# Graph attention layer followed by a top-one routed mixture of experts

A Trainium2 kernel in raw Bass, and a series of changes to it. Each change is traced through the code, then its result is given.

The kernel is written in raw engine streams ordered only by semaphores; the numbers below take B = 128, D = 256 and E = 16, so `KT` is 2 and `E * KT` is 32. `phase_a` runs each engine's `slot_fn` once per slot, slot number `it * BODY + k`, and each slot works on several graphs at fixed lags: statistics, normalised `x0`, transposes, matmuls with weights split into high and low parts, attention, residual rows, routing. Routed rows are scattered to `rowbuf` in DRAM; tiles of 128 rows are then loaded back, multiplied by one expert's weights in `expert`, combined in `finish` and scattered to `out`. The early tiles are woven into the graph slots through `woven`, the rest follow through `tailed` and closing loops. Expert weights are staged two experts at a time in `ewr`; ScalarE copies each piece to `ewh`, VectorE subtracts to get `ewl` and counts the piece in `s_ewl`.

## The inputs

The reference program's inputs, by name, type and shape:

~~~text
x: float32 [128, 128, 256]
adj: float32 [128, 128, 128]
L0_gnn_Wv: float32 [256, 256]
L0_gnn_bv: float32 [256]
L0_gnn_aw: float32 [512, 1]
L0_gnn_ab: float32 [1]
L0_gnn_Wk: float32 [3, 256, 256]
L0_gnn_bk: float32 [3, 256]
L0_ffn_switch_w: float32 [16, 256]
L0_ffn_switch_b: float32 [16]
L0_ffn_expert_w: float32 [16, 256, 256]
L0_ffn_expert_b: float32 [16, 256]
~~~

## The kernel

This version passes the check below. Parts that the changes do not touch are left out, as marked.

~~~python
from contextlib import ExitStack
import concourse.bass as bass
from concourse import mybir
P = 128
ALU = mybir.AluOpType
ACT = mybir.ActivationFunctionType
F32 = mybir.dt.float32
F32R = mybir.dt.float32r
BF16 = mybir.dt.bfloat16
U32 = mybir.dt.uint32
I32 = mybir.dt.int32
AX_X = mybir.AxisListType.X
EPS = 1e-5
ROW_EPS = 1e-12
SLOPE = 0.2
CAPACITY_FACTOR = 1.2
BODY = 16
G = 4
FILL_AT = 1
NOWHERE = 1.0e6
LAG_X1 = 2
LAG_XFT = 3
LAG_ROUTE = 7
LAG_OUT = 10
LEAD_STATS = 7
LEAD_X0 = 2
LEAD_XT = 1
FIRST_STEP = 4
LAG_TILE = 16
REST = 2
def graph_then_experts(nc, x, adj, WvT, bv, aw, ab, Wk, bk, swT, sb_, ewT, eb, out):
    B, N, D = x.shape
    KT = D // P
    E = swT.shape[1]
    TOK = B * N
    CAP = int(CAPACITY_FACTOR * TOK / E)
    TILES = P * E
    TOP = E * CAP + E - 1
    ROWS = E * (P + CAP)
    TILE_U = E * P
    ROW = D + 4
    NMR, RSTD, PROB, TOKEN = D, D + 1, D + 2, D + 3
    NV = 4
    W0C = D + NV
    PASSES = B // BODY
    RB, RI, RY = 4, 8, 8
    EPP = 2
    NB = BODY // G
    NG = B // G
    WOVEN = B + 1 - FIRST_STEP * G - LAG_TILE
    STEPPED = (NG - FIRST_STEP) * G
    LASTS = 2 * E - 1
    NT = STEPPED + LASTS
    assert N == P and Wk.shape[0] == 3 and B % BODY == 0 and G == 4
    rowbuf = nc.dram_tensor("rowbuf", [ROWS, ROW], F32, kind="Internal").ap()
    parts = nc.dram_tensor("parts", [2, E, D], F32R, kind="Internal").ap()
    with ExitStack() as ctx:
        def sb(name, shape, dt=F32):
            return ctx.enter_context(nc.sbuf_tensor(name, shape, dt))
        def psum(name):
            return ctx.enter_context(nc.psum_tensor(name, [P, 512], F32))
        def sem(name):
            return ctx.enter_context(nc.semaphore(name))
# ... lines 64 to 91 left out
        w12l = sb("w12l", [P, KT, 2 * D], F32R)
        lent_w = sb("lent_w", [P, KT * W0C])
        w0r = lent_w[:].rearrange("p (t d) -> p t d", t=KT)
        w0h = sb("w0h", [P, KT, W0C], F32R)
        w0l = sb("w0l", [P, KT, W0C], F32R)
        lent_b = sb("lent_b", [P, 3 * D])
        bkr = lent_b[0:2, :].rearrange("p (k d) -> p k d", k=3)
        bks = sb("bks", [2, 2, D])
        bkh = sb("bkh", [P, D], F32R)
        bkl = sb("bkl", [2, D], F32R)
        ebr = sb("ebr", [E, D])
        ebh = sb("ebh", [E, D], F32R)
        ebl = sb("ebl", [E, D], F32R)
        ebp = sb("ebp", [P, E * D], F32R)
        ewr = sb("ewr", [P, EPP, KT, D])
        ewh = sb("ewh", [P, E, KT, D], F32R)
# ... lines 108 to 176 left out
        stop = sb("stop", [P, LASTS])
        over = sb("over", [P, LASTS])
        mask = sb("mask", [P, LASTS])
        p16 = sb("p16", [P, 1])
        d_v = sem("d_v")
        d_w = sem("d_w")
        d_bkh = sem("d_bkh")
        d_eb = sem("d_eb")
        d_ebp = sem("d_ebp")
        s_eb = sem("s_eb")
        s_ebz = sem("s_ebz")
        d_ew = [sem(f"d_ew{q}") for q in range(EPP)]
        d_x = [sem(f"d_x{q}") for q in range(NB)]
# ... lines 190 to 257 left out
        block = ctx.enter_context(nc.Block())
        def phase_a(eng, slot_fn, first, last):
            def run(it, lo, hi):
                for k in range(lo, hi):
                    slot_fn(it, k)
            run(0, first, BODY)
            for it in range(1, PASSES - 1):
                run(it, 0, BODY)
            run(PASSES - 1, 0, BODY + last)
        def valid(it, rel):
            return not isinstance(it, int) or 0 <= it * BODY + rel < B
        def ge(eng, s, value):
            if not isinstance(value, int) or value > 0:
                eng.wait_ge(s, value)
        def alone(eng):
            eng.sem_inc(s_passed, 1)
        def bat(it, rel):
            return it * NB + rel // G
        def xr(i):
            return 2 + i % 2 if i < WOVEN else i % RB
        def before_in(i):
            return max((j for j in range(max(0, i - RB), i) if xr(j) == xr(i)), default=-1)
        def step_of(i):
            return min(i // G, STEPPED // G) + 1
        def woven(it, k):
            i = it * BODY + k - FIRST_STEP * G - LAG_TILE
            return i if 0 <= i < WOVEN else None
        def tailed(it, k):
            i = it * BODY + k - (B + 1 + REST) + WOVEN
            return i if i >= WOVEN else None
        fill = rin[:, RI - 1, :]
        ewh_f = ewh[:].rearrange("p e t f -> p (e t f)")
        ewl_f = ewl[:].rearrange("p e t f -> p (e t f)")
        ewr_f = ewr[:].rearrange("p e t f -> p (e t f)")
        EW = KT * D
        def piece_at(it, k):
            m = it * BODY + k - 1
            return m if 0 <= m < E * KT else None
        def piece(w, m):
            return w[:, m * D:(m + 1) * D]
        def staged(m):
            return ewr_f[:, m % (EPP * KT) * D:(m % (EPP * KT) + 1) * D]
        @block.sync
        def _(sp):
# ... lines 302 to 304 left out
            def load(c, q):
                sp.dma_start(xin[:, q * G:(q + 1) * G, :], xd[c]).then_inc(d_x[q], 16)
                sp.dma_start(ain[:, q * G:(q + 1) * G, :], ad[c]).then_inc(d_a[q], 16)
            def load_expert(e):
                if e >= EPP:
                    sp.wait_ge(s_ewl, (e - EPP + 1) * KT)
                sp.dma_start(ewr[:, e % EPP], ewT[e].rearrange("(t p) f -> p t f", p=P)).then_inc(d_ew[e % EPP], 16)
            sp.dma_start(xin[:, 0:G, :], xd[0]).then_inc(d_x[0], 16)
            sp.dma_start(wvt, WvT.rearrange("(t p) d -> p t d", p=P)).then_inc(d_v, 16)
            sp.dma_start(awt[:], aw.rearrange("p (h t) -> p h t", h=2)).then_inc(d_v, 16)
            sp.dma_start(bvt[:], bv).then_inc(d_v, 16)
            sp.dma_start(abt[:], ab.rearrange("(a o) -> a o", a=1).to_broadcast([P, 1])).then_inc(d_v, 16)
            for r in range(2):
                sp.dma_start(bkr[r:r + 1, :, :], bk.rearrange("(a k) d -> a k d", a=1)).then_inc(d_w, 16)
            for kt in range(KT):
                ks = slice(kt * P, (kt + 1) * P)
                sp.dma_start(w12r[:, kt, 0:D], Wk[2, ks, :]).then_inc(d_w, 16)
                sp.dma_start(w12r[:, kt, D:2 * D], Wk[1, ks, :]).then_inc(d_w, 16)
                sp.dma_start(w0r[:, kt, 0:D], Wk[0, ks, :]).then_inc(d_w, 16)
            sp.dma_start(xin[:, G:2 * G, :], xd[1]).then_inc(d_x[1], 16)
            sp.dma_start(ain[:, 0:G, :], ad[0]).then_inc(d_a[0], 16)
            sp.dma_start(swb[:], sb_.rearrange("(a o) -> a o", a=1).to_broadcast([P, E])).then_inc(d_w, 16)
            sp.dma_start(sw[:], swT.rearrange("(t p) e -> p t e", p=P)).then_inc(d_w, 16)
            sp.dma_start(ain[:, G:2 * G, :], ad[1]).then_inc(d_a[1], 16)
            sp.dma_start(ebr[:], eb).then_inc(d_eb, 16)
            sp.wait_ge(s_vc, KT + 4)
            sp.dma_start(bkh[1:2, :].bitcast(F32), bkl[0:1, :].bitcast(F32)).then_inc(d_bkh, 16)
            load(2, 2)
            load_expert(0)
            for q in range(3, NB):
                load(q, q)
            load_expert(1)
            sp.wait_ge(s_eb, 2)
# ... lines 338 to 342 left out
            def store(c):
                sp.wait_ge(s_odw, (c + 1) * G)
                par = c % 2
                sp.dma_start(outd[c], od[:, par * G:(par + 1) * G, :]).then_inc(d_out[par], 16)
            def load_tile(i):
                if i >= RI:
                    sp.wait_ge(b_fin, i - RI + 1)
                first = sp.value_load(tab_row[0:1, i:i + 1], min_val=0, max_val=TOP)
                sp.dma_start(rin[:, i % RI, :], rowbuf[bass.ds(first, P, E), :]).then_inc(d_row[i % RI], 16)
            def load_step(c):
                sp.wait_ge(d_scat[c % NB], 16 * G * (c // NB + 1))
                if c == FIRST_STEP:
                    sp.wait_ge(d_fill, 16)
# ... lines 356 to 359 left out
            for c in range(NG + 3):
# ... lines 361 to 366 left out
                if c + NB < NG:
                    sp.wait_ge(s_x1, (c + 1) * G)
                    load(c + NB, c % NB)
                if 2 * c + 4 < E:
# ... lines 371 to 381 left out
        def _(pool):
            pool.memset(fill, 0.0).then_inc(s_pc, 1)
            pool.wait_ge(s_pc, 1)
            pool.memset(rin[:, RI - 1, TOKEN:ROW], NOWHERE).then_inc(s_fill, 1)
            pool.memset(onesf[:], 1.0).then_inc(s_pc, 1)
            pool.memset(steps_bf[:], float(E)).then_inc(s_pc, 1)
            pool.memset(mhalf[:], -0.5).then_inc(s_pc, 1)
            pool.memset(cvec[:], 0.0).then_inc(s_pc, 1)
            pool.memset(w0r[:, :, D:W0C], 0.0).then_inc(s_pc, 1)
            pool.memset(two_ones[:].bitcast(F32), 0.0).then_inc(s_pc, 1)
            pool.memset(bkh[:].bitcast(F32), 0.0).then_inc(s_pc, 1)
            pool.wait_ge(s_pc, 8)
            pool.memset(two_ones[0:2, :].bitcast(F32), 1.0).then_inc(s_pc, 1)
            pool.affine_select(ident[:], onesf[:], pattern=[[1, P]], compare_op=ALU.is_equal, fill=0.0,
                               base=0, channel_multiplier=-1).then_inc(s_pc, 1)
            pool.affine_select(before_bf[:], steps_bf[:], pattern=[[1, P]], compare_op=ALU.is_gt, fill=0.0,
                               base=0, channel_multiplier=-1).then_inc(s_pc, 1)
            pool.iota(rev[:], pattern=[[0, G], [-1, E]], base=E, channel_multiplier=0,
                      allow_small_or_imprecise_dtypes=True).then_inc(s_pc, 1)
            pool.iota(pos[:, 1, G * E:(G + 1) * E], pattern=[[1, E]], base=0, channel_multiplier=0,
                      allow_small_or_imprecise_dtypes=True).then_inc(s_pc, 1)
            pool.iota(rows[:, 0:G, TOKEN], pattern=[[P, G]], base=0, channel_multiplier=1,
                      allow_small_or_imprecise_dtypes=True).then_inc(s_tok, 1)
            def slot_fn(it, k):
                g = k + LEAD_X0
                if valid(it, g):
                    q = g // G % 2
                    if g % G == 0:
                        pool.wait_ge(s_ve1, bat(it, g) + 1)
                        pool.tensor_tensor(r1[:, q, :], ve1[:, q, :], mhalf[:], ALU.pow).then_inc(s_r1, 1)
                        pool.wait_ge(s_r1, bat(it, g) + 1)
                    ge(pool, s_x0t, it * BODY + g - 1)
                    alone(pool)
                    pool.tensor_scalar(x0[:, g % 2, :], xin[:, g % BODY, :], nm1[:, q, g % G:g % G + 1],
                                       r1[:, q, g % G:g % G + 1], ALU.add, ALU.mult).then_inc(s_x0, 1)
                i = woven(it, k - 1)
                if i is not None:
                    scatter(i)
                g = k - LAG_X1 - G
                if g % G == 0 and valid(it, g):
                    r = g % BODY
                    pool.wait_ge(s_ve2, bat(it, g) + 1)
                    pool.tensor_tensor(rows[:, r:r + G, RSTD], ve2[:, g // G % 2, :], mhalf[:],
                                       ALU.pow).then_inc(s_r2, 1)
                g = k - LAG_OUT
                if valid(it, g):
                    r = g % BODY
                    b2 = g // G % 2
                    i = b2 * G + g % G
                    if it * BODY + g == 0:
                        pool.wait_ge(d_fill, 16)
                        alone(pool)
                    if g % G == 0:
                        pool.wait_ge(s_slot, bat(it, g) + 1)
                        if not (isinstance(it, int) and it == 0 and g == 0):
                            pool.wait_ge(s_tok, bat(it, g))
                            alone(pool)
                            rp = (r - G) % BODY
                            pool.tensor_scalar(rows[:, r:r + G, TOKEN], rows[:, rp:rp + G, TOKEN],
                                               float(G * P), None, ALU.add).then_inc(s_tok, 1)
                        pool.wait_ge(s_tok, bat(it, g) + 1)
                        alone(pool)
                    pool.indirect_dma_start(
                        out=rowbuf, out_offset=bass.IndirectOffsetOnAxis(ap=idx[:, i:i + 1], axis=0),
                        in_=rows[:, r, :], in_offset=None, bounds_check=last_row, oob_is_err=False,
                    ).then_inc(d_scat[r // G], 16)
                if it * BODY + k > B:
                    i = tailed(it, k)
                    if i is not None and i > WOVEN:
                        scatter(i - 1)
            def scatter(i):
                c = min(i // G + FIRST_STEP, NG - 1)
                if i % G == 0 and i <= STEPPED - G:
                    if i == 0:
                        for b in range(c):
                            pool.wait_ge(d_out[b % 2], 16 * (b // 2 + 1))
                    pool.wait_ge(d_out[c % 2], 16 * (c // 2 + 1))
                pool.wait_ge(b_fin, i + 1)
                pool.indirect_dma_start(
                    out=out.rearrange("g n d -> (g n) d"),
                    out_offset=bass.IndirectOffsetOnAxis(ap=tok[:, i % RY:i % RY + 1], axis=0),
                    in_=yo[:, i % RY, :], in_offset=None, bounds_check=top_row, oob_is_err=False,
                ).then_inc(b_sc[i % RY], 16)
            pool.iota(done[:], pattern=[[1, E]], base=0, channel_multiplier=0,
                      allow_small_or_imprecise_dtypes=True).then_inc(s_tk, 1)
            pool.iota(most[:], pattern=[[1, E]], base=E * CAP, channel_multiplier=0,
                      allow_small_or_imprecise_dtypes=True).then_inc(s_tk, 1)
            pool.iota(nth[:], pattern=[[TILE_U, LASTS]], base=0, channel_multiplier=0,
                      allow_small_or_imprecise_dtypes=True).then_inc(s_tk, 1)
            pool.iota(p16[:], pattern=[[0, 1]], base=0, channel_multiplier=E,
                      allow_small_or_imprecise_dtypes=True).then_inc(s_tk, 1)
            pool.memset(ones_e[:], 1.0).then_inc(s_tk, 1)
            pool.memset(full[:], 0).then_inc(s_tk, 1)
# ... lines 475 to 477 left out
            pool.wait_ge(s_tk, 9)
            pool.iota(step_u[:, :, E - 1], pattern=[[TILE_U, LASTS]], base=TILE_U, channel_multiplier=0,
                      allow_small_or_imprecise_dtypes=True).then_inc(s_tk, 1)
            last_row = pool.to_reg(ROWS - 1)
            top_row = pool.to_reg(TOK - 1)
            pool.memset(ebp[:].bitcast(F32), 0.0).then_inc(s_ebz, 1)
            pool.wait_ge(s_pc, 13)
            phase_a(pool, slot_fn, -LEAD_X0, LAG_OUT)
            for i in range(WOVEN + LAG_OUT - REST - 2, NT):
                scatter(i)
        @block.scalar
        def _(act):
            act.wait_ge(s_fill, 1)
            act.wait_ge(d_w, 16 * (3 * KT + 4))
            act.copy(w12h[:], w12r).then_inc(s_wh, 1)
            def slot_fn(it, k):
                g = k + LEAD_XT
                gx = k - LAG_XFT
                if it == 0 and k == FILL_AT:
                    act.dma_start(rowbuf[0:E * P].rearrange("(p o) r -> p o r", o=E),
                                  fill.rearrange("p (o r) -> p o r", o=1).to_broadcast([P, E, ROW])).then_inc(d_fill, 16)
                if valid(it, g):
                    act.wait_ge(s_x0t, it * BODY + g + 1)
# ... lines 501 to 505 left out
                if valid(it, g):
                    act.wait_ge(s_tt, it * BODY + g + 1)
                    act.copy(tt[:, g % 2, :], ps_t[:, P:2 * P]).then_inc(s_tte, 1)
                go = k - LAG_OUT
                if valid(it, go):
                    b2 = go // G % 2
                    j = go % G
                    if j == 0:
                        act.wait_ge(s_slot, bat(it, go) + 1)
                        ge(act, d_out[b2], 16 * 2 * it + 16 * ((go // G - b2) // 2))
                    act.activation(od[:, b2 * G + j, :], rows[:, go % BODY, 0:D], ACT.Identity,
                                   bias=oc[:, b2, j:j + 1], scale=oa[:, b2, j:j + 1]).then_inc(s_odw, 1)
                if valid(it, g):
                    act.wait_ge(s_tz2, it * BODY + g + 1)
                    act.copy(z1[:, g % 2, :], ps_z12[g % 2][:, D:2 * D]).then_inc(s_z1, 1)
                i = woven(it, k)
                if i is not None:
# ... lines 523 to 533 left out
                if g % G == 0 and valid(it, g):
                    q = g // G % 2
                    act.wait_ge(s_mv2, it * BODY + g + G)
                    act.mul(nm2[:, q, :], mv2[:, q * G:(q + 1) * G, 0], -1.0)
                    act.add(ve2[:, q, :], mv2[:, q * G:(q + 1) * G, 1], EPS).then_inc(s_ve2, 1)
                g = k + LEAD_STATS - G
                if g % G == 0 and valid(it, g):
                    q = g // G % 2
                    act.wait_ge(s_mv1, it * BODY + g + G)
                    act.mul(nm1[:, q, :], mv1[:, q * G:(q + 1) * G, 0], -1.0)
                    act.add(ve1[:, q, :], mv1[:, q * G:(q + 1) * G, 1], EPS).then_inc(s_ve1, 1)
                g = k - LAG_ROUTE
                if g % G == 0 and valid(it, g):
                    act.wait_ge(s_df, bat(it, g) + 1)
                    act.activation(ex[:], df[:], ACT.Exp).then_inc(s_ex, 1)
                m = piece_at(it, k + 1)
                if m is not None:
                    act.wait_ge(d_ew[m // KT % EPP], 16 * (m // KT // EPP + 1))
                    act.copy(piece(ewh_f, m), staged(m)).then_inc(s_ewh, 1)
                i = woven(it, k + 1)
                if i is not None:
                    norm(i)
                if it * BODY + k == B + 1:
# ... lines 557 to 571 left out
            def high(i):
                act.wait_ge(b_xt, i + 1)
                src = ps_tile if i < WOVEN else ps_bx[i % 3]
                act.copy(xth[:, xr(i), :], src[:, 0:D]).then_inc(b_hi, 1)
            def tile(i):
                if i + 2 < NT:
                    high(i + 2)
                if i + 3 < NT:
                    norm(i + 3)
# ... lines 581 to 584 left out
        def _(dve):
            vc = [0]
            def link(ins):
                vc[0] += 1
                ins.then_inc(s_vc, 1)
                dve.wait_ge(s_vc, vc[0])
            def set_up():
                dve.wait_ge(d_w, 16 * (3 * KT + 4))
                link(dve.tensor_tensor(bks[:, 0, :], bkr[:, 0, :], bkr[:, 1, :], ALU.add))
                link(dve.tensor_tensor(bks[:, 1, :], bks[:, 0, :], bkr[:, 2, :], ALU.add))
                link(dve.tensor_copy(bkh[0:2, :], bks[:, 1, :]))
                link(dve.tensor_tensor(bkl[:], bks[:, 1, :], bkh[0:2, :].bitcast(F32), ALU.subtract))
                dve.wait_ge(s_wh, 1)
                link(dve.tensor_tensor(w12l[:], w12r, w12h[:].bitcast(F32), ALU.subtract))
                dve.wait_ge(s_pe0, 1)
                for kt in range(KT):
                    dve.tensor_copy(w0r[:, kt, D:D + 2], ps_set[:, 2 * kt:2 * kt + 2])
                link(dve.tensor_copy(cjs[:], ps_set[:, 2 * KT:2 * KT + 2]))
                link(dve.tensor_scalar(w0r[:, :, D + 2], w0r[:, :, D + 1], SLOPE, None, ALU.mult))
                link(dve.tensor_copy(w0h[:], w0r))
                link(dve.tensor_tensor(w0l[:], w0r, w0h[:].bitcast(F32), ALU.subtract))
                link(dve.tensor_tensor(csum[:, 0:1], cjs[:, 0:1], cjs[:, 1:2], ALU.add))
                link(dve.tensor_tensor(cvec[:, 1:2], csum[:, 0:1], abt[:], ALU.add))
                link(dve.tensor_scalar(cvec[:, 2:3], cvec[:, 1:2], SLOPE, None, ALU.mult))
            def expert_biases(it, k):
# ... lines 610 to 612 left out
                if isinstance(it, int) and it == 0 and k == 1:
                    dve.wait_ge(s_eb, 1)
                    dve.tensor_tensor(ebl[:], ebr[:], ebh[:].bitcast(F32), ALU.subtract).then_inc(s_eb, 1)
            def slot_fn(it, k):
                def n(rel):
                    return it * BODY + rel + 1
                def step(lag):
                    c, rest = divmod(it * BODY + k - lag, G)
                    return c if rest == 0 and FIRST_STEP <= c < NG - 1 else None
# ... lines 622 to 625 left out
                routes = gr % G == 0 and valid(it, gr)
                places = gp % G == 0 and valid(it, gp)
                gf = gp - 1
                completes = gf % G == 0 and valid(it, gf)
                g = k - LAG_X1
                if valid(it, g):
                    r = g % BODY
                    dve.wait_ge(s_tz1, n(g))
                    if g % G == 0:
                        ge(dve, d_scat[r // G], it * 16 * G + 16 * G * (g // BODY))
                        ge(dve, s_odw, it * BODY + g - BODY + G)
                    dve.scalar_tensor_tensor(rows[:, r, 0:D], ps_z0[g % 2][:, 0:D], 0.0, xin[:, r, :],
                                             ALU.max, ALU.add).then_inc(s_x1, 1)
                i = woven(it, k - 1)
                if i is not None:
                    finish(i)
                if routes:
                    scaled_logits(it, gr)
                if places:
                    sum_probs(it, gp)
                if completes:
                    norm_field(it, gf)
                g = k + LEAD_XT
                if valid(it, g):
# ... lines 650 to 652 left out
                    dve.tensor_tensor(xtl[:, g % 2, :], ps_xt[:, 0:D], xth[:, g % 2, :].bitcast(F32),
                                      ALU.subtract).then_inc(s_x0l, 1)
                if counts is not None:
                    backlog(counts)
# ... lines 657 to 671 left out
                if valid(it, g):
                    dve.wait_ge(s_x1, n(g))
                    dve.bn_stats(st2[:, g % 2, :], rows[:, g % BODY, 0:D]).then_inc(s_st2, 1)
                if routes:
                    top_logit(it, gr)
# ... lines 677 to 679 left out
                if valid(it, g):
                    dve.wait_ge(s_z0, n(g))
                    dve.tensor_tensor(svs[:, g % 2, :], ps_z0[g % 2][:, D:W0C], cvec[:], ALU.add).then_inc(s_sv, 1)
                if counts is not None:
                    running(counts)
# ... lines 685 to 712 left out
                if valid(it, g):
                    if g % G == 0:
                        dve.wait_ge(d_x[g % BODY // G], 16 * it + 16 * (g // BODY) + 16)
                    dve.bn_stats(st1[:, g % 2, :], xin[:, g % BODY, :]).then_inc(s_st1, 1)
                if counts is not None:
                    rises(counts)
                i = woven(it, k)
                if i is not None:
                    low(i)
                m = piece_at(it, k)
                if m is not None:
                    dve.wait_ge(s_ewh, m + 1)
                    dve.tensor_tensor(piece(ewl_f, m), staged(m), piece(ewh_f, m).bitcast(F32),
                                      ALU.subtract).then_inc(s_ewl, 1)
                if counts is not None:
                    steps(counts)
                if routes:
# ... lines 730 to 732 left out
                if valid(it, g):
                    dve.wait_ge(s_e, n(g))
                    dve.tensor_tensor(em[:, c, :], e1[:, c, :], e2[:, c, :], ALU.max).then_inc(s_em, 1)
                if routes:
                    one_hot(it, gr)
                if places:
                    positions(it, gp)
                if valid(it, g):
# ... lines 741 to 743 left out
                    dve.tensor_tensor_reduce(al[:, c, :], ain[:, g % BODY, :], em[:, c, :], 1.0, ROW_EPS,
                                             ALU.mult, ALU.add, rs[:, c:c + 1]).then_inc(s_al, 1)
                if places:
                    own_positions(it, gp)
# ... lines 748 to 767 left out
            NRO = 11
            def over_experts(v):
                return v.rearrange("p (g o) -> p g o", o=1).to_broadcast([P, G, E])
            def per_expert(v):
                return v.rearrange("p (g e) -> p g e", e=E)
            def centred():
                dve.wait_ge(s_sws, 1)
                dve.scalar_tensor_tensor(
                    swc[:], ps_log[:, 2 * G * E:2 * G * E + E].rearrange("p (o e) -> p o e", o=1)
                    .to_broadcast([P, KT, E]), -1.0 / D, sw[:], ALU.mult, ALU.add).then_inc(s_swc, 1)
            def scaled_logits(it, g):
                b = bat(it, g)
                r = g % BODY
                dve.wait_ge(s_log, b + 1)
                dve.wait_ge(s_r2, b + 1)
                dve.tensor_tensor(lg[:], per_expert(ps_log[:, g // G % 2 * G * E:(g // G % 2 + 1) * G * E]),
                                  over_experts(rows[:, r:r + G, RSTD]), ALU.mult).then_inc(s_lgr, 1)
            def add_bias(it, g):
                b = bat(it, g)
                dve.wait_ge(s_lgr, b + 1)
                dve.tensor_tensor(lg[:], lg[:], swb[:].rearrange("p (o e) -> p o e", o=1).to_broadcast([P, G, E]),
                                  ALU.add).then_inc(s_lgb, 1)
            def top_logit(it, g):
                dve.wait_ge(s_lgb, bat(it, g) + 1)
                dve.tensor_reduce(mx[:], lg[:], AX_X, ALU.max).then_inc(s_ro, 1)
            def differences(it, g):
                dve.wait_ge(s_ro, bat(it, g) * NRO + 1)
                dve.tensor_tensor(df[:], lg[:], over_experts(mx[:]), ALU.subtract).then_inc(s_df, 1)
            def candidates(it, g):
                dve.wait_ge(s_df, bat(it, g) + 1)
                dve.scalar_tensor_tensor(wr[:], df[:], 0.0, rev[:], ALU.is_equal, ALU.mult).then_inc(s_ro, 1)
            def first_candidate(it, g):
                dve.wait_ge(s_ro, bat(it, g) * NRO + 2)
                dve.tensor_reduce(mr[:], wr[:], AX_X, ALU.max).then_inc(s_ro, 1)
            def one_hot(it, g):
                dve.wait_ge(s_ro, bat(it, g) * NRO + 3)
                dve.tensor_tensor(oh[:, g // G % 2], rev[:], over_experts(mr[:]), ALU.is_equal).then_inc(s_oh, 1)
            def sum_probs(it, g):
                dve.wait_ge(s_ex, bat(it, g) + 1)
                dve.tensor_reduce(sx[:], ex[:], AX_X, ALU.add).then_inc(s_ro, 1)
            def probability(it, g):
                r = g % BODY
                dve.wait_ge(s_ro, bat(it, g) * NRO + 4)
                dve.reciprocal(rows[:, r:r + G, PROB], sx[:]).then_inc(s_ro, 1)
# ... lines 812 to 820 left out
            def own_positions(it, g):
                b2 = g // G % 2
                dve.wait_ge(s_pos, bat(it, g) + 1)
                dve.wait_ge(s_oh, bat(it, g) + 1)
                dve.tensor_tensor(sel[:], oh[:, b2], per_expert(pos[:, b2, 0:G * E]), ALU.mult).then_inc(s_ro, 1)
            def own_rows(it, g):
                dve.wait_ge(s_ro, bat(it, g) * NRO + 6)
                dve.tensor_reduce(slot[:], sel[:], AX_X, ALU.add).then_inc(s_ro, 1)
            def fields(it, g):
                r = g % BODY
                return bat(it, g), g // G % 2, r, rows[:, r:r + G, :]
            def norm_field(it, g):
                b, b2, r, f = fields(it, g)
                dve.wait_ge(s_r2, b + 1)
                dve.tensor_tensor(f[:, :, NMR], nm2[:, b2, :], f[:, :, RSTD], ALU.mult).then_inc(s_ro, 1)
            def dropped(it, g):
                b, b2, r, f = fields(it, g)
                dve.wait_ge(s_ro, b * NRO + 7)
                dve.tensor_scalar(far[:], slot[:], float(E * CAP), NOWHERE, ALU.is_ge, ALU.mult).then_inc(s_ro, 1)
                dve.tensor_tensor(pr[:], f[:, :, PROB], f[:, :, RSTD], ALU.mult).then_inc(s_ro, 1)
# ... lines 841 to 847 left out
            def row_of_token(it, g):
                b, b2, r, f = fields(it, g)
                ge(dve, d_scat[(r // G - 2) % NB], it * 16 * G + 16 * G * ((g // G - 2) // NB + 1))
                dve.scalar_tensor_tensor(idx[:, b2 * G:(b2 + 1) * G], far[:], float(E * P), slot[:], ALU.add,
                                         ALU.add).then_inc(s_slot, 1)
            NPK = 12
            def by_tile(v, n):
                return v.rearrange("p (t o) -> p t o", o=1).to_broadcast([P, n, E])
            def by_expert(v, n):
                return v.rearrange("p (o e) -> p o e", o=1).to_broadcast([P, n, E])
            def count_of(c):
                return pos[:, c % 2, G * E:(G + 1) * E]
            def after(c, n):
                dve.wait_ge(s_pick, (c - FIRST_STEP) * NPK + n)
# ... lines 862 to 869 left out
            def whole_tiles(c):
                after(c, 1)
                dve.tensor_scalar(full[:, 1:1 + E], left[:], -TILE_U, None, ALU.bitwise_and).then_inc(s_pick, 1)
            def running(c):
                after(c, 2)
                dve.tensor_tensor_scan(upto[:], ones_e[:], full[:], 0.0, ALU.mult, ALU.add).then_inc(s_pick, 1)
            def starts(c):
                after(c, 3)
                dve.tensor_tensor(start[:, 0:E], done[:], upto[:, 0:E], ALU.subtract).then_inc(s_pick, 1)
            def passed(c):
                dve.tensor_tensor(past[:, 0:G, :], by_expert(upto[:, 1:1 + E], G), by_tile(nth[:, 0:G], G),
                                  ALU.is_gt).then_inc(s_pick, 1)
            def rises(c):
                after(c, 4)
                dve.tensor_tensor(rise[:], start[:, 0:E], start[:, 1:1 + E], ALU.subtract).then_inc(s_pick, 1)
            def steps(c):
                after(c, 6)
                dve.tensor_tensor(pick[:, 0:G, :], step_u[:, 0:G, :], by_expert(rise[:], G),
                                  ALU.add).then_inc(s_pick, 1)
            def picked(c):
                after(c, 7)
                dve.tensor_tensor(pick[:, 0:G, :], pick[:, 0:G, :], past[:, 0:G, :], ALU.mult).then_inc(s_pick, 1)
# ... lines 892 to 901 left out
            def reached(c):
                dve.scalar_tensor_tensor(want[:], start[:, 0:E], float(G * TILE_U), done[:], ALU.add,
                                         ALU.max).then_inc(s_pick, 1)
            def limits(c):
                dve.tensor_tensor(have[:], full[:, 1:1 + E], done[:], ALU.add).then_inc(s_pick, 1)
            def advanced(c):
                after(c, 11)
                dve.tensor_tensor(done[:], want[:], have[:], ALU.min).then_inc(s_pick, 1)
# ... lines 910 to 924 left out
                def link(n, ins):
                    ins.then_inc(s_pick, 1)
                    after(NG, n)
# ... lines 928 to 949 left out
            def low(i):
                dve.wait_ge(b_hi, i + 1)
                src = ps_tile if i < WOVEN else ps_bx[i % 3]
                dve.tensor_tensor(xtl[:, xr(i), :], src[:, 0:D], xth[:, xr(i), :].bitcast(F32),
                                  ALU.subtract).then_inc(b_lo, 1)
            def finish(i):
                c, r = i % RY, i % RI
                src = ps_tile[:, D:2 * D] if i < WOVEN else ps_by[i % 2][:, 0:D]
                dve.wait_ge(b_y, i + 1)
                ge(dve, b_sc[c], 16 * (i // RY))
                if i < STEPPED:
                    dve.tensor_copy(tok[:, c:c + 1], rin[:, r, TOKEN:ROW])
                else:
                    dve.tensor_tensor(tok[:, c:c + 1], rin[:, r, TOKEN:ROW], mask[:, i - STEPPED:i - STEPPED + 1],
                                      ALU.max)
                dve.scalar_tensor_tensor(yo[:, c, :], src, rin[:, r, PROB:PROB + 1],
                                         rin[:, r, 0:D], ALU.mult, ALU.add).then_inc(b_fin, 1)
            def tile(i):
                if i + 2 < NT:
                    low(i + 2)
                finish(i)
            dve.wait_ge(s_pc, 13)
            dve.wait_ge(d_v, 16 * 4)
            for t in range(KT):
                link(dve.tensor_scalar(bvb[:, t, :], onesf[:], bvt[:, t:t + 1], None, ALU.mult))
            for k in range(-LEAD_STATS, -LEAD_STATS + G + 1):
                slot_fn(0, k)
            set_up()
# ... lines 978 to 981 left out
        def _(pe):
            pe.wait_ge(d_v, 16 * 4)
            pe.wait_ge(s_vc, KT)
            for kt in range(KT):
                for t in range(KT):
# ... lines 987 to 991 left out
            mm.then_inc(s_pe0, 1)
            def product(psum_out, part, lhs_h, lhs_l, rhs_h, rhs_l, start=False, stop=False):
                return pe.matmul(psum_out, lhs_l if part == 2 else lhs_h, rhs_l if part == 1 else rhs_h,
                                 start=start, stop=stop, skip_group_check=True)
            PARTS = [(part, t) for part in range(3) for t in range(KT)]
            def slot_fn(it, k):
                def n(rel):
                    return it * BODY + rel + 1
                c = k % 2
                def times_w(psum_out, w_h, w_l, steps, stop):
                    for part, t in steps:
                        ts = slice(t * P, (t + 1) * P)
                        mm = product(psum_out, part, xth[:, c, ts], xtl[:, c, ts], w_h[:, t, :], w_l[:, t, :],
                                     start=(part == 0 and t == 0), stop=stop and (part, t) == PARTS[-1])
                    return mm
# ... lines 1007 to 1012 left out
                if valid(it, gx):
                    pe.wait_ge(s_x1, n(gx))
                    for t in range(KT):
                        mm = pe.transpose(ps_xt[:, D + t * P:D + (t + 1) * P], rows[:, gx % BODY, t * P:(t + 1) * P],
# ... lines 1017 to 1019 left out
                    pe.wait_ge(s_x0, n(g))
                    for t in range(KT):
                        mm = pe.transpose(ps_xt[:, t * P:(t + 1) * P], x0[:, g % 2, t * P:(t + 1) * P], ident[:])
                    mm.then_inc(s_x0t, 1)
                if valid(it, k):
                    if isinstance(it, int) and it * BODY + k == 0:
                        pe.wait_ge(d_w, 16 * (3 * KT + 4))
                        pe.wait_ge(s_vc, KT + 12)
                    if valid(it, k - 2):
                        pe.wait_ge(s_z1, n(k - 2))
                    times_w(ps_z12[c][:], w12h, w12l, PARTS[:3], False)
                g = k - 1
                d = g % 2
                if valid(it, g):
                    pe.wait_ge(s_tm, n(g))
                    gr = k - LAG_ROUTE - 2
                    if gr % G == 0 and valid(it, gr):
                        pe.wait_ge(s_pos, bat(it, gr) + 1)
                    pe.transpose(ps_t[:, P:2 * P], tm[:, d, :], ident[:]).then_inc(s_tt, 1)
                if valid(it, k):
                    if valid(it, k - 2):
                        pe.wait_ge(s_x1, n(k - 2))
                    times_w(ps_z0[c][:, 0:W0C], w0h, w0l, PARTS, True).then_inc(s_z0, 1)
                if valid(it, g):
                    pe.wait_ge(s_tte, n(g))
                    pe.wait_ge(s_z2, n(g))
                    pe.matmul(ps_z12[d][:, D:2 * D], tt[:, d, :], z2[:, d, :], start=False, stop=True,
                              skip_group_check=True).then_inc(s_tz2, 1)
                i = woven(it, k)
                if i is not None:
                    turn(i)
                gr = k - LAG_ROUTE - 1
                if gr % G == 0 and valid(it, gr):
                    pe.wait_ge(s_oh, bat(it, gr) + 1)
                    if not valid(it, g):
                        pe.wait_ge(s_pos, bat(it, gr))
                    ohf = oh[:, gr // G % 2].rearrange("p g e -> p (g e)")
                    o = 2 * P
# ... lines 1058 to 1060 left out
                    pe.matmul(ps_t[:, o:o + G * E], before_bf[:], ohf, start=False, stop=True,
                              skip_group_check=True).then_inc(s_pre, 1)
                if valid(it, k):
                    times_w(ps_z12[c][:], w12h, w12l, PARTS[3:4], False)
                    pe.wait_ge(s_sv, n(k))
                    pe.transpose(ps_t[:, 0:P], svs[:, c, 0:1].to_broadcast([P, P]), ident[:]).then_inc(s_st, 1)
                    times_w(ps_z12[c][:], w12h, w12l, PARTS[4:], True).then_inc(s_z12, 1)
                if valid(it, gx):
                    j = gx % G
# ... lines 1070 to 1076 left out
                        mm = pe.matmul(ps_log[:, (b2 * G + j) * E:(b2 * G + j + 1) * E], xft[:, t * P:(t + 1) * P], swc[:, t, :],
                                       start=(t == 0), stop=(t == KT - 1), skip_group_check=True)
                    if j == G - 1:
                        mm.then_inc(s_log, 1)
                if valid(it, g):
                    pe.wait_ge(s_z1, n(g))
                    pe.matmul(ps_z0[d][:, 0:D], tt[:, d, :], z1[:, d, :], start=False, stop=False,
                              skip_group_check=True)
                    if isinstance(it, int) and it * BODY + g == 0:
                        pe.wait_ge(d_bkh, 16)
                    pe.matmul(ps_z0[d][:, 0:D], two_ones[:], bkh[:], start=False, stop=True,
                              skip_group_check=True).then_inc(s_tz1, 1)
                if it * BODY + k == 1:
                    for t in range(KT):
                        mm = pe.matmul(ps_log[:, 2 * G * E:2 * G * E + E], onesf[:], sw[:, t, :],
                                       start=(t == 0), stop=(t == KT - 1))
                    mm.then_inc(s_sws, 1)
# ... lines 1094 to 1114 left out
                mm.then_inc(b_xt, 1)
            def expert(i):
                if i == 0:
                    pe.wait_ge(d_ebp, 48)
                    pe.wait_ge(s_ewl, E * KT)
                if i == WOVEN:
                    pe.wait_ge(s_x1, B)
                if i >= WOVEN + 2:
                    pe.wait_ge(b_fin, i - 1)
                pe.wait_ge(s_tab, step_of(i))
                e = pe.value_load(tab_exp[0:1, i:i + 1], min_val=0, max_val=E - 1)
                pe.wait_ge(b_lo, i + 1)
                y = ps_tile[:, D:2 * D] if i < WOVEN else ps_by[i % 2][:, 0:D]
# ... lines 1128 to 1133 left out
                pe.matmul(y, two_ones[:], ebp[:, bass.ds(e * D, D)], start=False, stop=True,
                          skip_group_check=True).then_inc(b_y, 1)
            def tile(i):
                if i + 2 < NT:
                    turn(i + 2)
                expert(i)
# ... lines 1140 to 1142 left out
def kernel(x, adj, L0_gnn_Wv, L0_gnn_bv, L0_gnn_aw, L0_gnn_ab, L0_gnn_Wk, L0_gnn_bk, L0_ffn_switch_w,
# ... lines 1144 to 1156 left out
    for name, a in ins.items():
        a = np.ascontiguousarray(a)
        arrays[f"in_{name}"] = a
        args.append(nc.dram_tensor(f"in_{name}", a.shape, mybir.dt.from_np(a.dtype), kind="ExternalInput").ap())
    out = nc.dram_tensor("out_0", list(x.shape), mybir.dt.float32, kind="ExternalOutput").ap()
# ... lines 1162 to 1165 left out
~~~

## The check

Each version is built for the chip and then run in the instruction-level simulator with its race detector on. The run must end, and the outputs must be finite and agree with the reference within bounds. A version can fail by a data race (a PSUM bank conflict among them), a semaphore race, a deadlock, NaN or inf, wrong values, a read of memory that it has not written, or a refusal by the build. The simulator fills memory that was never written with NaN and refuses most reads of bytes that still belong to an earlier tile.

## Change 1, to the kernel above

~~~diff
--- before.py
+++ after.py
@@ -481,7 +481,7 @@
             last_row = pool.to_reg(ROWS - 1)
             top_row = pool.to_reg(TOK - 1)
             pool.memset(ebp[:].bitcast(F32), 0.0).then_inc(s_ebz, 1)
-            pool.wait_ge(s_pc, 13)
+            pool.wait_ge(s_pc, 12)
             phase_a(pool, slot_fn, -LEAD_X0, LAG_OUT)
             for i in range(WOVEN + LAG_OUT - REST - 2, NT):
                 scatter(i)
~~~

The change lowers the count of `s_pc` that the Pool stream waits for before `phase_a` from 13 to 12. Two things are to be checked: whether every constant that Pool's `slot_fn` reads, `mhalf` among them, is complete at the lower count, and whether the `iota` into `pos[:, 1, G * E:(G + 1) * E]` is still ordered before every access to those bytes.

Pool's set-up adds to `s_pc` 13 times. `fill`, `onesf`, `steps_bf`, `mhalf`, `cvec`, `w0r`, `two_ones` and `bkh` are 1 to 8; `two_ones[0:2, :]`, `ident`, `before_bf`, `rev` and `pos` are 9 to 13. `pool.wait_ge(s_pc, 8)` stands where exactly eight increments have been issued, so it passes only when all eight instructions are complete. `slot_fn` reads `mhalf`, the fourth, in its two `ALU.pow` calls. Its other operands are covered by other waits, among them `s_ve1`, `s_r1`, `s_ve2`, `s_slot`, `s_tok`, and `b_fin` in `scatter`. Its one `s_pc` constant is therefore complete well before the edited line.

The 13th increment belongs to the `iota` into `pos[:, 1, G * E:(G + 1) * E]`. Pool's `slot_fn` and `scatter` name `pos` nowhere, so an `iota` still running when `phase_a` begins shares no bytes with them. `positions`, `own_positions` and `count_of` name `pos` in the Vector stream, whose first line of work is `dve.wait_ge(s_pc, 13)`. All 13 increments are needed there, so the `iota` has completed before any Vector access.

Verdict: it passes the check.

Result: the version passed the check.

## Change 2, to the kernel above

~~~diff
--- before.py
+++ after.py
@@ -968,7 +968,7 @@
                 if i + 2 < NT:
                     low(i + 2)
                 finish(i)
-            dve.wait_ge(s_pc, 13)
+            dve.wait_ge(s_pc, 12)
             dve.wait_ge(d_v, 16 * 4)
             for t in range(KT):
                 link(dve.tensor_scalar(bvb[:, t, :], onesf[:], bvt[:, t:t + 1], None, ALU.mult))
~~~

The change lowers the count of `s_pc` that the Vector stream waits for before its set-up from 13 to 12. Two things are to be checked: whether the Pool `iota` into `pos[:, 1, G * E:(G + 1) * E]` is ordered before the Vector engine's first read of it, and whether `onesf`, `cvec`, `rev` and `ident` are complete at the lower count for their readers.

The `iota` into `pos` makes the 13th increment of `s_pc`. `pool.wait_ge(s_pc, 13)` still stands before `phase_a`, so everything Pool's `slot_fn` issues follows that `iota`'s completion, including the `ALU.pow` that adds to `s_r2`. On the Vector engine `positions(it, gp)` comes after `sum_probs(it, gp)` of the same slot, which for batch 0 waits `s_ex` ≥ 1. ScalarE adds that after `s_df` ≥ 1; `differences` needs `s_ro`, `top_logit` needs `s_lgb`, `add_bias` needs `s_lgr`, and `scaled_logits` waits `s_r2` ≥ 1. The first read of the carried counts thus lies behind Pool's wait for 13.

`onesf` and `cvec` are increments 2 and 5. The ninth is issued only after `pool.wait_ge(s_pc, 8)`, so a count of 12 includes both, before `bvb` and `set_up` use them. `rev`, the 12th, is read by `candidates`, which waits `s_df` ≥ 1 and so inherits the `s_r2` chain. `ident`, the 10th, serves Tensor transposes; the first, of `x0`, waits `s_x0`, which Pool adds to inside `phase_a`. Every reader follows its writer.

Verdict: it passes the check.

Result: the version passed the check.

## Change 3, to the kernel above

This one passes the check and is taken as given; some later changes start from it.

~~~diff
--- before.py
+++ after.py
@@ -26,7 +26,7 @@
 LEAD_X0 = 2
 LEAD_XT = 1
 FIRST_STEP = 4
-LAG_TILE = 16
+LAG_TILE = 14
 REST = 2
 def graph_then_experts(nc, x, adj, WvT, bv, aw, ab, Wk, bk, swT, sb_, ewT, eb, out):
     B, N, D = x.shape
@@ -290,9 +290,10 @@
         ewl_f = ewl[:].rearrange("p e t f -> p (e t f)")
         ewr_f = ewr[:].rearrange("p e t f -> p (e t f)")
         EW = KT * D
-        def piece_at(it, k):
-            m = it * BODY + k - 1
-            return m if 0 <= m < E * KT else None
+        def pieces_at(it, k):
+            s = it * BODY + k - 1
+            first = s if s < 24 else 24 + 2 * (s - 24)
+            return [m for m in range(first, first + (1 if s < 24 else 2)) if 0 <= m < E * KT]
         def piece(w, m):
             return w[:, m * D:(m + 1) * D]
         def staged(m):
@@ -424,31 +425,34 @@
                     pool.tensor_tensor(rows[:, r:r + G, RSTD], ve2[:, g // G % 2, :], mhalf[:],
                                        ALU.pow).then_inc(s_r2, 1)
                 g = k - LAG_OUT
-                if valid(it, g):
+                if valid(it, g) and g % G == 0:
                     r = g % BODY
-                    b2 = g // G % 2
-                    i = b2 * G + g % G
                     if it * BODY + g == 0:
                         pool.wait_ge(d_fill, 16)
                         alone(pool)
-                    if g % G == 0:
-                        pool.wait_ge(s_slot, bat(it, g) + 1)
-                        if not (isinstance(it, int) and it == 0 and g == 0):
-                            pool.wait_ge(s_tok, bat(it, g))
-                            alone(pool)
-                            rp = (r - G) % BODY
-                            pool.tensor_scalar(rows[:, r:r + G, TOKEN], rows[:, rp:rp + G, TOKEN],
-                                               float(G * P), None, ALU.add).then_inc(s_tok, 1)
-                        pool.wait_ge(s_tok, bat(it, g) + 1)
+                    pool.wait_ge(s_slot, bat(it, g) + 1)
+                    if it * BODY + g > 0:
+                        pool.wait_ge(s_tok, bat(it, g))
                         alone(pool)
-                    pool.indirect_dma_start(
-                        out=rowbuf, out_offset=bass.IndirectOffsetOnAxis(ap=idx[:, i:i + 1], axis=0),
-                        in_=rows[:, r, :], in_offset=None, bounds_check=last_row, oob_is_err=False,
-                    ).then_inc(d_scat[r // G], 16)
+                        rp = (r - G) % BODY
+                        pool.tensor_scalar(rows[:, r:r + G, TOKEN], rows[:, rp:rp + G, TOKEN],
+                                           float(G * P), None, ALU.add).then_inc(s_tok, 1)
+                    pool.wait_ge(s_tok, bat(it, g) + 1)
+                    alone(pool)
+                if valid(it, g) and g % G < 2:
+                    for h in range(2):
+                        row_scatter(g - g % G + 2 * (g % G) + h)
                 if it * BODY + k > B:
                     i = tailed(it, k)
                     if i is not None and i > WOVEN:
                         scatter(i - 1)
+            def row_scatter(g):
+                r = g % BODY
+                i = g // G % 2 * G + g % G
+                pool.indirect_dma_start(
+                    out=rowbuf, out_offset=bass.IndirectOffsetOnAxis(ap=idx[:, i:i + 1], axis=0),
+                    in_=rows[:, r, :], in_offset=None, bounds_check=last_row, oob_is_err=False,
+                ).then_inc(d_scat[r // G], 16)
             def scatter(i):
                 c = min(i // G + FIRST_STEP, NG - 1)
                 if i % G == 0 and i <= STEPPED - G:
@@ -546,8 +550,7 @@
                 if g % G == 0 and valid(it, g):
                     act.wait_ge(s_df, bat(it, g) + 1)
                     act.activation(ex[:], df[:], ACT.Exp).then_inc(s_ex, 1)
-                m = piece_at(it, k + 1)
-                if m is not None:
+                for m in pieces_at(it, k + 1):
                     act.wait_ge(d_ew[m // KT % EPP], 16 * (m // KT // EPP + 1))
                     act.copy(piece(ewh_f, m), staged(m)).then_inc(s_ewh, 1)
                 i = woven(it, k + 1)
@@ -719,8 +722,7 @@
                 i = woven(it, k)
                 if i is not None:
                     low(i)
-                m = piece_at(it, k)
-                if m is not None:
+                for m in pieces_at(it, k):
                     dve.wait_ge(s_ewh, m + 1)
                     dve.tensor_tensor(piece(ewl_f, m), staged(m), piece(ewh_f, m).bitcast(F32),
                                       ALU.subtract).then_inc(s_ewl, 1)
~~~

## Change 4, on top of change 3

~~~diff
--- before.py
+++ after.py
@@ -970,7 +970,7 @@
                 if i + 2 < NT:
                     low(i + 2)
                 finish(i)
-            dve.wait_ge(s_pc, 13)
+            dve.wait_ge(s_pc, 12)
             dve.wait_ge(d_v, 16 * 4)
             for t in range(KT):
                 link(dve.tensor_scalar(bvb[:, t, :], onesf[:], bvt[:, t:t + 1], None, ALU.mult))
@@ -1025,8 +1025,8 @@
                     mm.then_inc(s_x0t, 1)
                 if valid(it, k):
                     if isinstance(it, int) and it * BODY + k == 0:
-                        pe.wait_ge(d_w, 16 * (3 * KT + 4))
-                        pe.wait_ge(s_vc, KT + 12)
+                        pe.wait_ge(d_w, 16 * (3 * KT + 3))
+                        pe.wait_ge(s_vc, KT + 10)
                     if valid(it, k - 2):
                         pe.wait_ge(s_z1, n(k - 2))
                     times_w(ps_z12[c][:], w12h, w12l, PARTS[:3], False)
~~~

The change lowers the Vector stream's wait on `s_pc` to 12 and the Tensor stream's first-slot waits on `d_w` and `s_vc` by one and two steps. Two things are to be checked: whether `w12l`, `w0h`, `w0l` and `sw` are ordered before the matmuls that read them, and whether the `iota` into `pos` is ordered before the Vector engine reads it.

With `KT` = 2 the `link` calls count `s_vc` in order: `bvb` takes 1 to `KT`, the four bias steps `KT + 1` to `KT + 4`, `w12l` `KT + 5`, `cjs` and the `SLOPE` product the next two, `w0h` `KT + 8`, `w0l` `KT + 9`, `csum` `KT + 10`. Each `link` waits for its own count, so `KT + 10` means `w12l`, `w0h` and `w0l` are written. `w12h` precedes `w12l` through `s_wh`. The two `cvec` steps left over feed the Vector add into `svs`, behind their own `link` waits; no printed matmul reads `cvec`. For `sw`, `set_up` opens with `dve.wait_ge(d_w, 16 * (3 * KT + 4))`, all ten transfers, so any `s_vc` beyond `KT` already implies `sw` has landed. The Tensor engine reads it in slot 1, after the slot 0 wait.

The `iota` into `pos` adds the 13th `s_pc`, and Pool enters `phase_a` only after `pool.wait_ge(s_pc, 13)`. `scaled_logits` waits `s_r2` ≥ 1, added inside `phase_a`. `sum_probs`, ahead of `positions` in its slot, waits `s_ex`, which needs `s_df` and hence those logits. The Vector read follows the `iota`.

Verdict: it passes the check.

Result: the version passed the check.

## Change 5, on top of change 3

~~~diff
--- before.py
+++ after.py
@@ -290,10 +290,9 @@
         ewl_f = ewl[:].rearrange("p e t f -> p (e t f)")
         ewr_f = ewr[:].rearrange("p e t f -> p (e t f)")
         EW = KT * D
-        def pieces_at(it, k):
-            s = it * BODY + k - 1
-            first = s if s < 24 else 24 + 2 * (s - 24)
-            return [m for m in range(first, first + (1 if s < 24 else 2)) if 0 <= m < E * KT]
+        def piece_at(it, k):
+            m = it * BODY + k - 1
+            return m if 0 <= m < E * KT else None
         def piece(w, m):
             return w[:, m * D:(m + 1) * D]
         def staged(m):
@@ -550,7 +549,8 @@
                 if g % G == 0 and valid(it, g):
                     act.wait_ge(s_df, bat(it, g) + 1)
                     act.activation(ex[:], df[:], ACT.Exp).then_inc(s_ex, 1)
-                for m in pieces_at(it, k + 1):
+                m = piece_at(it, k + 1)
+                if m is not None:
                     act.wait_ge(d_ew[m // KT % EPP], 16 * (m // KT // EPP + 1))
                     act.copy(piece(ewh_f, m), staged(m)).then_inc(s_ewh, 1)
                 i = woven(it, k + 1)
@@ -722,7 +722,8 @@
                 i = woven(it, k)
                 if i is not None:
                     low(i)
-                for m in pieces_at(it, k):
+                m = piece_at(it, k)
+                if m is not None:
                     dve.wait_ge(s_ewh, m + 1)
                     dve.tensor_tensor(piece(ewl_f, m), staged(m), piece(ewh_f, m).bitcast(F32),
                                       ALU.subtract).then_inc(s_ewl, 1)
~~~

The change returns the expert-weight split to one piece per slot through `piece_at`, keeping `LAG_TILE` at 14 and the paired row scatters. Two things are to be checked: whether the Vector stream issues all `E * KT` increments of `s_ewl` before its `finish(0)` waits on `b_y`, and whether each `ewr` half is refilled only after its pieces have been read.

`piece_at` returns slot − 1, so the Vector stream subtracts piece 0 in slot 1 and piece 29 in slot 30; pieces 30 and 31 stand in slots 31 and 32. `woven` gives tile 0 at 16 + 14 = 30, and `finish` is called with `woven(it, k - 1)`, so `finish(0)` is in Vector slot 31. Inside the slot it stands near the top, ahead of the `piece_at` block. Before `finish(0)` the stream therefore holds 30 increments of `s_ewl`, not `E * KT` = 32.

For `ewr`, `load_expert(e)` waits for `(e - EPP + 1) * KT`, which counts every piece of experts 0 to e − 2, each subtracted after ScalarE's copy through `s_ewh`. The largest, for expert 15, is 28, which 30 covers. Each half is refilled only after its readers.

The first place closes a circle. `finish(0)` waits `b_y` ≥ 1, added by the last matmul of `expert(0)`. `expert(0)` stops at `pe.wait_ge(s_ewl, E * KT)`, short by two. Those two subtractions are queued behind `finish(0)` on the Vector engine, which cannot pass. Neither engine moves again.

Verdict: it deadlocks.

Result: the version deadlocked.

~~~text
DeadlockException: Deadlock detected!
simulate(): machine quiescent with 13 timeline(s) still parked — deadlock:
  Core 0: PE waits for DVE, DVE waits for PE.
  Core 0: PE is stuck at I-13922 (EventSemaphore, just before kernel.py:1128): s_ewl (Sem175) is 30 and must be >= 32. DVE I-7892 (TensorTensor, kernel.py:728) would add 1, but comes 20 instructions after I-7858, where DVE is stuck; 1 more instruction would add to it.
  Core 0: DVE is stuck at I-7858 (TensorCopy, kernel.py:964): b_y (Sem191) is 0 and must be >= 1. PE I-13961 (Matmult, kernel.py:1137) would add 1, but comes 15 instructions after I-13922, where PE is stuck; 142 more instructions would add to it.
  Core 0: PL is stuck at I-2710 (DMACopy,
~~~

## Change 6, on top of change 3

~~~diff
--- before.py
+++ after.py
@@ -26,7 +26,7 @@
 LEAD_X0 = 2
 LEAD_XT = 1
 FIRST_STEP = 4
-LAG_TILE = 14
+LAG_TILE = 16
 REST = 2
 def graph_then_experts(nc, x, adj, WvT, bv, aw, ab, Wk, bk, swT, sb_, ewT, eb, out):
     B, N, D = x.shape
~~~

The change sets `LAG_TILE` back to 16 while keeping the doubled expert pieces and the paired row scatters. Two things are to be checked: whether `woven`, `tailed` and Pool's closing `scatter` loop still cover every tile exactly once with the new `WOVEN`, and whether the order set by `pieces_at` lets `s_ewl` reach `E * KT` before any engine blocks on `expert(0)`.

With `LAG_TILE` = 16, `WOVEN` is 128 + 1 − 16 − 16 = 97. `woven` maps slots 32 to 128 onto tiles 0 to 96, and `tailed` gives `WOVEN` first at slot `B + 1 + REST` = 131. Pool calls `scatter(i)` with `woven(it, k - 1)`, slots 33 to 129, tiles 0 to 96. Its tail calls `scatter(i - 1)` only for i above 97, so slot 132 sends tile 97. Pool's last slot is 128 + `LAG_OUT` − 1 = 137, where `tailed` is 103 and tile 102 goes out. The closing loop starts at 97 + 10 − 2 − 2 = 103 and ends at `NT` − 1. Each tile is sent once, with no gap at either seam.

`pieces_at` does not depend on `LAG_TILE`: single pieces 0 to 23 in Vector slots 1 to 24, then four pairs in slots 25 to 28, with ScalarE's copies one slot earlier. `low(0)` is now in Vector slot 32 and `finish(0)`, the wait on `b_y`, in slot 33. All 32 increments of `s_ewl` stand at least four slots ahead of both, so `pe.wait_ge(s_ewl, E * KT)` is satisfied without any result of `expert(0)`.

Verdict: it passes the check.

Result: the version passed the check.

## Change 7, on top of change 1

~~~diff
--- before.py
+++ after.py
@@ -95,10 +95,9 @@
         w0h = sb("w0h", [P, KT, W0C], F32R)
         w0l = sb("w0l", [P, KT, W0C], F32R)
         lent_b = sb("lent_b", [P, 3 * D])
-        bkr = lent_b[0:2, :].rearrange("p (k d) -> p k d", k=3)
-        bks = sb("bks", [2, 2, D])
-        bkh = sb("bkh", [P, D], F32R)
-        bkl = sb("bkl", [2, D], F32R)
+        bkr = lent_b[:].rearrange("p (k d) -> p k d", k=3)
+        bias = sb("bias", [P, D])
+        hb = sb("hb", [P, 2, D])
         ebr = sb("ebr", [E, D])
         ebh = sb("ebh", [E, D], F32R)
         ebl = sb("ebl", [E, D], F32R)
@@ -180,7 +179,7 @@
         p16 = sb("p16", [P, 1])
         d_v = sem("d_v")
         d_w = sem("d_w")
-        d_bkh = sem("d_bkh")
+        s_hb = sem("s_hb")
         d_eb = sem("d_eb")
         d_ebp = sem("d_ebp")
         s_eb = sem("s_eb")
@@ -314,8 +313,7 @@
             sp.dma_start(awt[:], aw.rearrange("p (h t) -> p h t", h=2)).then_inc(d_v, 16)
             sp.dma_start(bvt[:], bv).then_inc(d_v, 16)
             sp.dma_start(abt[:], ab.rearrange("(a o) -> a o", a=1).to_broadcast([P, 1])).then_inc(d_v, 16)
-            for r in range(2):
-                sp.dma_start(bkr[r:r + 1, :, :], bk.rearrange("(a k) d -> a k d", a=1)).then_inc(d_w, 16)
+            sp.dma_start(bkr, bk.rearrange("(a k) d -> a k d", a=1).to_broadcast([P, 3, D])).then_inc(d_w, 16)
             for kt in range(KT):
                 ks = slice(kt * P, (kt + 1) * P)
                 sp.dma_start(w12r[:, kt, 0:D], Wk[2, ks, :]).then_inc(d_w, 16)
@@ -327,8 +325,6 @@
             sp.dma_start(sw[:], swT.rearrange("(t p) e -> p t e", p=P)).then_inc(d_w, 16)
             sp.dma_start(ain[:, G:2 * G, :], ad[1]).then_inc(d_a[1], 16)
             sp.dma_start(ebr[:], eb).then_inc(d_eb, 16)
-            sp.wait_ge(s_vc, KT + 4)
-            sp.dma_start(bkh[1:2, :].bitcast(F32), bkl[0:1, :].bitcast(F32)).then_inc(d_bkh, 16)
             load(2, 2)
             load_expert(0)
             for q in range(3, NB):
@@ -389,8 +385,7 @@
             pool.memset(cvec[:], 0.0).then_inc(s_pc, 1)
             pool.memset(w0r[:, :, D:W0C], 0.0).then_inc(s_pc, 1)
             pool.memset(two_ones[:].bitcast(F32), 0.0).then_inc(s_pc, 1)
-            pool.memset(bkh[:].bitcast(F32), 0.0).then_inc(s_pc, 1)
-            pool.wait_ge(s_pc, 8)
+            pool.wait_ge(s_pc, 7)
             pool.memset(two_ones[0:2, :].bitcast(F32), 1.0).then_inc(s_pc, 1)
             pool.affine_select(ident[:], onesf[:], pattern=[[1, P]], compare_op=ALU.is_equal, fill=0.0,
                                base=0, channel_multiplier=-1).then_inc(s_pc, 1)
@@ -488,7 +483,7 @@
         @block.scalar
         def _(act):
             act.wait_ge(s_fill, 1)
-            act.wait_ge(d_w, 16 * (3 * KT + 4))
+            act.wait_ge(d_w, 16 * (3 * KT + 3))
             act.copy(w12h[:], w12r).then_inc(s_wh, 1)
             def slot_fn(it, k):
                 g = k + LEAD_XT
@@ -589,11 +584,9 @@
                 ins.then_inc(s_vc, 1)
                 dve.wait_ge(s_vc, vc[0])
             def set_up():
-                dve.wait_ge(d_w, 16 * (3 * KT + 4))
-                link(dve.tensor_tensor(bks[:, 0, :], bkr[:, 0, :], bkr[:, 1, :], ALU.add))
-                link(dve.tensor_tensor(bks[:, 1, :], bks[:, 0, :], bkr[:, 2, :], ALU.add))
-                link(dve.tensor_copy(bkh[0:2, :], bks[:, 1, :]))
-                link(dve.tensor_tensor(bkl[:], bks[:, 1, :], bkh[0:2, :].bitcast(F32), ALU.subtract))
+                dve.wait_ge(d_w, 16 * (3 * KT + 3))
+                link(dve.tensor_tensor(bias[:], bkr[:, 0, :], bkr[:, 1, :], ALU.add))
+                link(dve.tensor_tensor(bias[:], bias[:], bkr[:, 2, :], ALU.add))
                 dve.wait_ge(s_wh, 1)
                 link(dve.tensor_tensor(w12l[:], w12r, w12h[:].bitcast(F32), ALU.subtract))
                 dve.wait_ge(s_pe0, 1)
@@ -629,16 +622,22 @@
                 completes = gf % G == 0 and valid(it, gf)
                 g = k - LAG_X1
                 if valid(it, g):
+                    dve.wait_ge(s_tz1, n(g))
+                    if g > 1 or it > 0:
+                        dve.wait_ge(s_x1, it * BODY + g - 1)
+                    dve.tensor_tensor(hb[:, g % 2, :], ps_z0[g % 2][:, 0:D], bias[:], ALU.add).then_inc(s_hb, 1)
+                i = woven(it, k - 1)
+                if i is not None:
+                    finish(i)
+                g = k - LAG_X1
+                if valid(it, g):
                     r = g % BODY
-                    dve.wait_ge(s_tz1, n(g))
                     if g % G == 0:
                         ge(dve, d_scat[r // G], it * 16 * G + 16 * G * (g // BODY))
                         ge(dve, s_odw, it * BODY + g - BODY + G)
-                    dve.scalar_tensor_tensor(rows[:, r, 0:D], ps_z0[g % 2][:, 0:D], 0.0, xin[:, r, :],
-                                             ALU.max, ALU.add).then_inc(s_x1, 1)
-                i = woven(it, k - 1)
-                if i is not None:
-                    finish(i)
+                    dve.wait_ge(s_hb, n(g))
+                    dve.scalar_tensor_tensor(rows[:, r, 0:D], hb[:, g % 2, :], 0.0, xin[:, r, :], ALU.max,
+                                             ALU.add).then_inc(s_x1, 1)
                 if routes:
                     scaled_logits(it, gr)
                 if places:
@@ -968,7 +967,7 @@
                 if i + 2 < NT:
                     low(i + 2)
                 finish(i)
-            dve.wait_ge(s_pc, 13)
+            dve.wait_ge(s_pc, 12)
             dve.wait_ge(d_v, 16 * 4)
             for t in range(KT):
                 link(dve.tensor_scalar(bvb[:, t, :], onesf[:], bvt[:, t:t + 1], None, ALU.mult))
@@ -1080,11 +1079,7 @@
                         mm.then_inc(s_log, 1)
                 if valid(it, g):
                     pe.wait_ge(s_z1, n(g))
-                    pe.matmul(ps_z0[d][:, 0:D], tt[:, d, :], z1[:, d, :], start=False, stop=False,
-                              skip_group_check=True)
-                    if isinstance(it, int) and it * BODY + g == 0:
-                        pe.wait_ge(d_bkh, 16)
-                    pe.matmul(ps_z0[d][:, 0:D], two_ones[:], bkh[:], start=False, stop=True,
+                    pe.matmul(ps_z0[d][:, 0:D], tt[:, d, :], z1[:, d, :], start=False, stop=True,
                               skip_group_check=True).then_inc(s_tz1, 1)
                 if it * BODY + k == 1:
                     for t in range(KT):
@@ -1118,7 +1113,7 @@
                     pe.wait_ge(d_ebp, 48)
                     pe.wait_ge(s_ewl, E * KT)
                 if i == WOVEN:
-                    pe.wait_ge(s_x1, B)
+                    pe.wait_ge(s_hb, B)
                 if i >= WOVEN + 2:
                     pe.wait_ge(b_fin, i - 1)
                 pe.wait_ge(s_tab, step_of(i))
~~~

The change moves the bias from a matmul with `bkh` to a Vector add of `bias` into `hb`, which the residual step then reads. Two things are to be checked: whether `d_w` and `s_vc` reach every value that the Tensor stream waits for in its first slot, and whether each half of `hb` is read before it is overwritten two graphs later.

The bias load is now one broadcast `dma_start` where two stood. SP adds to `d_w` for it, for 3 · `KT` = 6 weight transfers, and for `swb` and `sw`: 9 transfers, 144. The ScalarE and Vector waits ask for `16 * (3 * KT + 3)` = 144. The Tensor stream's slot 0 lines are not in the diff: `pe.wait_ge(d_w, 16 * (3 * KT + 4))` asks for 160. The line after it asks `s_vc` for `KT + 12`, while `set_up` now has ten `link` calls, two for `bias` in place of four, so `s_vc` ends at `KT + 10`. That is a second unreachable count; the `d_w` line stands before it and is met first.

`hb[:, g % 2, :]` was last read by graph g − 2's `scalar_tensor_tensor`, which makes increment g − 1 of `s_x1`. The add waits `s_x1` ≥ `it * BODY + g - 1`, so each half is free when rewritten.

The Tensor engine therefore halts in slot 0 once all nine transfers have landed. Graph 0's `s_z0` and `s_st` never come: the Vector engine stops before `svs`, ScalarE behind the transpose that adds to `s_st`, which the Tensor engine never issues, and Pool for want of ScalarE's next `s_ve1`.

Verdict: it deadlocks.

Result: the version deadlocked.

~~~text
DeadlockException: Deadlock detected!
simulate(): machine quiescent with 11 timeline(s) still parked — deadlock:
  Core 0: PE is stuck at I-13191 (EventSemaphore, just before kernel.py:993): d_w (Sem101) is 144 and must be >= 160. Everything found on this core that adds to it has run; SP I-67 (DMACopy, kernel.py:325) is the last in program order.
  Core 0: PL is stuck at I-2516 (TensorTensor, kernel.py:406): s_ve1 (Sem132) is 1 and must be >= 2. ACT I-3714 (Activation, kernel.py:539) would add 1, but comes 12 instructions after I-3694, where ACT is stuck; 30 more instructions would add to it.
  Core 0: ACT is stuck at I-3694 (Activation, kernel.py:523): s_st (Sem142) is 0 and must be >= 1. PE I-13203 (Matmult, kernel.py:1065) would add 1, but comes 11 instructions after I-13191, where PE is stuck; 127 more instructions would add to it.
[cut]
~~~
